# A change to a kernel

A Trainium2 kernel in raw Bass. Each change is traced through the code before it is run; then its result is given, and at the end why.

## The inputs

From the reference program:

~~~python
kernel_name = 'mk_conv_attn_hybrid_d2_conv_nchw128_r2_bd0cf8'
~~~

The reference program's inputs, by name, type and shape:

~~~text
x: float32 [16, 64, 56, 56]
L0_conv_w2: float32 [64, 64, 1, 3]
L0_conv_p6w: float32 [1, 64, 7, 1]
L0_conv_w7: float32 [64, 1, 1, 5]
L0_conv_w8: float32 [64, 1, 5, 5]
L0_conv_p9w: float32 [1, 1, 7, 64]
L1_attn_mask: bool [4, 2048]
L1_attn_wq_w: float32 [1024, 64]
L1_attn_wq_b: float32 [1024]
L1_attn_wk_w: float32 [1024, 64]
L1_attn_wk_b: float32 [1024]
L1_attn_wv_w: float32 [1024, 64]
L1_attn_wv_b: float32 [1024]
L1_attn_dense_w: float32 [64, 1024]
L1_attn_dense_b: float32 [64]
L1_ffn_gate_w: float32 [32, 64]
L1_ffn_gate_b: float32 [32]
L1_ffn_weight1: float32 [32, 65, 256]
L1_ffn_weight2: float32 [32, 257, 64]
~~~

## The kernel

This version passes the check below. Parts that the changes do not touch are left out, as marked.

~~~python
import math
import concourse.bass as bass
from concourse import mybir
from contextlib import ExitStack
F32, F16, BF16 = mybir.dt.float32, mybir.dt.float16, mybir.dt.bfloat16
ALU = mybir.AluOpType
ACT = mybir.ActivationFunctionType
AX = mybir.AxisListType
P = 128
IMAGES, C, H, W = 16, 64, 56, 56
S = H * W
PAIRS = IMAGES // 2
HEADS = 16
FEAT = HEADS * C
NCHUNK = FEAT // P
ROWS = 8
PIX = ROWS * W
NPIX = S // PIX
TILES = (S + P - 1) // P
LAST = S - (TILES - 1) * P
GROUP = 2 * PIX // P
GROUPS = [(g, min(GROUP, TILES - g)) for g in range(0, TILES, GROUP)]
NG = len(GROUPS)
SUB = PIX // 2
COLGROUP = 8
STEPS = 2 * NPIX
# ... lines 27 to 50 left out
HALVES = (slice(0, C), slice(C, P))
# ... lines 52 to 64 left out
LN_EPS, GN_EPS, DEN_EPS = 1e-5, 1e-5, 1e-5
# ... lines 66 to 72 left out
    def __init__(self, sem, per_pair, setup=0, unit=1):
        self.sem, self.per, self.setup, self.unit = sem, per_pair, setup, unit
    def first(self, n):
        return self.sem, n * self.unit
    def at(self, pair, n):
        return self.sem, pair * (self.per * self.unit) + (self.setup + n) * self.unit
    def after(self, n):
        return self.sem, (self.setup + PAIRS * self.per + n) * self.unit
def program(nc, x, w2, p6w, w7, w8, p9w, wq_w, wq_b, wk_w, wk_b, wv_w, wv_b, dense_w, dense_b,
# ... lines 82 to 84 left out
    with ctx:
        ctx.enter_context(nc.allow_non_contiguous_dma(reason="small weights"))
        def sb(name, shape, dtype=F32):
            return ctx.enter_context(nc.sbuf_tensor(name, shape, dtype))
# ... lines 89 to 93 left out
        def g_window(row, col, rows):
            at = 4 + row * PITCH + col
            return G[:, at:at + rows * PITCH].rearrange("p (h w) -> p h w", w=PITCH)[:, :, 0:W]
        T2 = arena[:, S + GSIZE:].rearrange("p (h w) -> p h w", w=PADW2)
        QSIZE = NCHUNK * PIX
        region = sb("region", [P, COLS * P + 2 * S])
        Q = [region[:, i * QSIZE:(i + 1) * QSIZE].rearrange("p (c n) -> p c n", n=PIX) for i in range(3)]
# ... lines 101 to 104 left out
        KT = region[:, QSIZE + 4 * FEAT:QSIZE + 7 * FEAT].rearrange("p (b f) -> p b f", b=3)
        LG = region[0:C, COLS * P:COLS * P + S]
        WT = region[:, COLS * P:COLS * P + TILES * C].rearrange("p (t e) -> p t e", e=C)
        EW = region[0:C, COLS * P + S:COLS * P + 2 * S]
        Y = sb("Y", [P, S])
        un2 = sb("un2", [P, TILES * P])
        UN = {1: un1.rearrange("p (g c) -> p g c", c=C),
              2: un2[:, :].rearrange("p (g c) -> p g c", c=C)}
        UT = {1: un1.rearrange("p (t c) -> p t c", c=P), 2: un2[:, :].rearrange("p (t c) -> p t c", c=P)}
        SQ = sb("SQ", [P, 2 * GROUP, C])
        UHL = sb("UHL", [P, 2 * TILES, 2, C], F16)
        plane = sb("plane", [P, S])
        UTS = [plane[:, i * S // 2:(i + 1) * S // 2].bitcast(F16) for i in range(2)]
        U2 = plane[:, :]
        small = sb("small", [P, S])
        MW = [small[:, i * FEAT:(1 + i) * FEAT].rearrange("p (c o) -> p c o", o=P) for i in range(2)]
        KK = [small[:, 2 * FEAT + i * NCHUNK * STRIP:2 * FEAT + (i + 1) * NCHUNK * STRIP]
              .rearrange("p (c m) -> p c m", m=STRIP) for i in range(2)]
        uhl = UHL[:, :, :, :].rearrange("p g s c -> p (g s c)")
        L2 = uhl.bitcast(F32)[0:C, 0:S]
        PRODUCT = [uhl.bitcast(F32)[:, i * 2 * PIX:(i + 1) * 2 * PIX] for i in range(3)]
        EQ = sb("EQ", [P, 2, 2, PIX])
        WKH, WKL, WQH, WQL = (sb(n, [P, FEAT], F16) for n in ("WKH", "WKL", "WQH", "WQL"))
        BD = sb("BD", [P, HEADS, P + 2])
        D7 = sb("D7", [P, C])
# ... lines 130 to 149 stand in the diff
        W7C = sb("W7C", [P, 5])
        DBC = sb("DBC", [P, 1])
        GBC = sb("GBC", [C, 1])
        EPS = sb("EPS", [P, 1])
        NEG1 = sb("NEG1", [P, 1])
        BS = sb("BS", [P, NPIX, 6])
        MV = sb("MV", [P, 8])
        ST = sb("ST", [P, 2, 4, 2 * GROUP])
        MX = sb("MX", [C, 12])
        ps = {a: ctx.enter_context(nc.psum_tensor(f"ps_{a}", [P, 512 * (2 if a in "ABC" else 1)], F32))
              for a in "ABCDE"}
        turn = [0]
        def misc():
            turn[0] += 1
            return "ABC"[turn[0] % 3]
        def front_uses(first=0):
            return [(("t2", n), misc()) for n in range(first, NPIX)]
        def back_uses(routing):
            uses = [(("ucol", g), misc()) for g in range(len(COLGROUPS))]
            uses += [("t3", "D")]
            uses += [(("wt", g), misc()) for g in range(2)] if routing else []
            uses += [("t3t", misc())] + ([("pool", "E")] if routing else [])
            for g in range(NG):
                uses += [(("conv", g), misc())]
                uses += [(("yt", g - 1), misc())] if g in (1, 2) else []
                uses += [(("uts", i, 0), misc()) for i in range(2)] if g == 2 else []
            return uses
        def pair_uses(last):
# ... lines 178 to 188 left out
            for j in range(ALL_SLOTS):
# ... lines 190 to 193 left out
                uses += [(("dsum", (j - SUM_LAG) // 4), "E")] if slot_of_step(j, SUM_LAG) else []
# ... lines 195 to 202 left out
        final_uses += [(("add", q, n), "ABC"[(q * NPIX + n) % 3]) for q in range(PAIRS) for n in range(NPIX)]
# ... lines 204 to 220 left out
        class Here:
# ... lines 222 to 227 left out
            def area(self, key):
                return ps[order[self.span, key][0]]
# ... lines 230 to 244 left out
            def empty(self, key):
                return emptied_s[order[self.span, key][0]].sem, 1
# ... lines 247 to 250 left out
        def passed(eng):
            eng.sem_inc(waits_passed.sem, 1)
        loaded = signal("loaded", setup=1, unit=16 * 26)
        zeroed = signal("zeroed", setup=1)
        vstep = signal("vstep", per_pair=VLOOP, setup=VSETUP)
# ... lines 256 to 277 left out
        gstep = signal("gstep", 3 * STEPS)
        split_ready = signal("split_ready", STEPS)
# ... lines 280 to 317 left out
        lower, upper = slice(0, C), slice(C, P)
        ew = slice(COLS * P + S, COLS * P + 2 * S)
# ... lines 320 to 327 left out
        def _(sp):
            loads = [(IDN[:], ident_c), (AVG[:], avg_c), (CST[:], cst_c), (CS[:], cs_c)]
# ... lines 330 to 333 left out
            for i in range(2):
                half = slice(i * C, (i + 1) * C)
# ... lines 336 to 351 left out
            def pair_of_images(here):
                pair = here.pair
                for w in here.all_before():
                    sp.wait_ge(*w)
                    passed(sp)
# ... lines 357 to 361 left out
                passed(sp)
# ... lines 363 to 391 left out
            last_load(4)
            for w in end.all_emptied([("eo", 0), ("eo", 1)]):
                sp.wait_ge(*w)
            sp.dma_start(o_keep, EO).then_inc(o_stored.sem, 16)
            sp.wait_ge(*o_stored.after(1))
            sp.wait_ge(*od_zeroed.after(1))
            o_v = o_keep.rearrange("(q i) e o -> i e q o", i=2)
            for first, half in ((0, C), (2, 0), (4, C), (6, 0)):
                for i in range(2):
                    at, qs = half + i * EXPERTS, slice(first, first + 2)
                    sp.dma_start(OD[at:at + EXPERTS, qs, i * C:(i + 1) * C],
                                 o_v[i][:, qs]).then_inc(od_loaded.sem, 16)
            for k in range(PAIRS):
                b, n = last_buffer(k)
                q = LAST_ORDER[k]
                for w in end.all_emptied([("add", k, n) for n in range(NPIX)]):
                    sp.wait_ge(*w)
                sp.dma_start(out_v[q * P:(q + 1) * P, :], LT[b]).then_inc(last_out[b].sem, 16)
                if 2 <= k < PAIRS - BACK + 1:
                    last, turns = last_buffer(k - 1)
                    sp.wait_ge(*last_out[last].after(turns))
                    last_load(k - 1 + BACK)
            for b in range(1 + BACK):
                sp.wait_ge(*last_out[b].after(sum(last_buffer(k)[0] == b for k in range(PAIRS))))
        @block.gpsimd
# ... lines 417 to 423 stand in the diff
            pool.memset(ST[:, :, :, :], 1.0).then_inc(zeroed.sem, 1)
            pool.memset(arena[:, S:], 0.0)
            pool.memset(small[:, 2 * FEAT:], 0.0)
            for u in (region, un2):
                pool.memset(u[:, (TILES - 1) * P:TILES * P], 0.0)
            pool.memset(PT[:, :, :], 1.0).then_inc(zeroed.sem, 1)
            pool.wait_ge(*loaded.first(1))
            def pair_of_images(here):
                pair = here.pair
                for k in range(KTILES):
                    i, t = divmod(k, TILES)
                    if i == 0 and t % GROUP == 0:
                        pool.wait_ge(*un1_ready.at(pair, t // GROUP + 1))
                    if k >= 3:
                        pool.wait_ge(*products_done(k - 3, here))
                    r = tile_rows(t)
                    pool.tensor_tensor(
                        out=UA[0:r, k % 3], op=ALU.mult,
                        in0=UN[1][0:r, 2 * t + i:2 * t + i + 1, :].broadcast_to([r, 2, C]),
                        in1=CS[0:r, t, :].unsqueeze(2).broadcast_to([r, 2, C]),
                    ).then_inc(ua_ready.sem, 1)
                def tap_sum(m):
                    cut = slice(m % POOL_UNITS * 2 * PIX, (m % POOL_UNITS + 1) * 2 * PIX)
                    if m >= POOL_UNITS:
                        pool.wait_ge(*pool_taps.at(pair + 1, m - POOL_UNITS + 1))
                        passed(pool)
                    pool.wait_ge(*product_ready.at(pair + 1, m + 1))
                    pool.tensor_tensor(out=X[:, cut], in0=X[:, cut], in1=PRODUCT[m % 3],
                                       op=ALU.add).then_inc(pool_taps.sem, 1)
                def split(s):
                    pool.wait_ge(*recip_ready.at(pair, s + 1))
                    if s >= 2:
# ... lines 456 to 474 stand in the diff
                    if here.span == "loop" and POOL_LAG <= j < POOL_LAG + POOL_PIECES:
                        tap_sum(j - POOL_LAG)
            with pool.Fori(0, PAIRS - 1) as pair:
                pair_of_images(Here("loop", pair))
            pair_of_images(Here("last", PAIRS - 1))
            pool.wait_ge(*Here("last").emptied("pool"))
            pool.memset(OD, 0.0).then_inc(od_zeroed.sem, 1)
        @block.scalar
        def _(act):
            act.wait_ge(*zeroed.first(1))
            act.wait_ge(*loaded.first(1))
            def group_norm(here):
                act.wait_ge(*here.filled("gvar"))
                act.activation(MV[:, 6:7], here.area("gvar")[:, 0:1], ACT.Sqrt, bias=EPS[:, 0:1])\
                    .then_inc(*here.empty("gvar"))
            def front(here, chunks):
                for n in chunks:
                    key = ("t2", n)
                    act.wait_ge(*here.filled(key))
                    act.activation(T2[:, 3 + n * ROWS:3 + (n + 1) * ROWS, 2:2 + W],
                                   here.area(key)[:, 0:PIX].rearrange("p (h w) -> p h w", w=W),
                                   ACT.Copy).then_inc(*here.empty(key))
            def tokens(here, which, g):
                key, (t, m) = ({1: "yt", 2: "yt2"}[which], g), GROUPS[g]
                act.wait_ge(*here.filled(key))
# ... lines 500 to 504 left out
                ins.then_inc(*here.empty(key))
# ... lines 506 to 515 left out
            def split_tokens(here, g):
                for i in range(2):
# ... lines 518 to 520 left out
                    act.activation(UTS[i][:, t * P:t * P + n], here.area(key)[:, 0:512].bitcast(F16)[:, 0:n],
                                   ACT.Copy).then_inc(*here.empty(key))
            def routing_weights(here):
                for g in range(2):
# ... lines 525 to 531 left out
                    ins.then_inc(*here.empty(key))
            def back(here, pair, routing):
                for g, (j, m) in enumerate(COLGROUPS):
                    key = ("ucol", g)
                    act.wait_ge(*here.filled(key))
                    act.activation(UCOL[0:HALFP, j:j + m, :],
                                   here.area(key)[0:HALFP, 0:m * P].rearrange("p (j c) -> p j c", c=P),
                                   ACT.Copy).then_inc(*here.empty(key))
# ... lines 540 to 563 left out
            def products_out(here, i):
                for b in range(1 + i):
# ... lines 566 to 568 left out
                    act.activation(AT[i][:, b * wide:(b + 1) * wide], here.area(key)[:, 0:wide], ACT.Copy)\
                        .then_inc(*here.empty(key))
            def pair_of_images(here):
# ... lines 572 to 591 left out
                for j in range(ALL_SLOTS):
                    if j < SLOTS:
                        key = ("qp", *divmod(j, 4))
                        act.wait_ge(*here.filled(key))
                        act.activation(EQ[:, j % 2], here.area(key)[:, :]
                                       .rearrange("p (c n) -> p c n", c=2)[:, :, 0:PIX],
# ... lines 598 to 607 left out
                for g, (t, m) in enumerate(GROUPS):
                    key, n = ("u2", g), min(S - t * P, m * P)
                    act.wait_ge(*here.filled(key))
                    act.activation(U2[:, t * P:t * P + n], here.area(key)[:, 0:n], ACT.Copy)\
                        .then_inc(*here.empty(key))
                for n in range(NPIX):
                    key = ("lg", n)
                    act.wait_ge(*here.filled(key))
                    act.activation(LG[:, n * PIX:(n + 1) * PIX], here.area(key)[0:C, 0:PIX], ACT.Identity,
                                   bias=GBC[:, 0:1]).then_inc(*here.empty(key))
# ... lines 618 to 632 left out
            act.activation(HID, end.area("hid")[:, :].rearrange("p (a e b) -> p a e b", a=2, b=IMAGES),
                           ACT.Gelu).then_inc(*end.empty("hid"))
        @block.vector
        def _(dve):
            links = [0]
            now = [vstep.first]
            def link(ins):
                links[0] += 1
                ins.then_inc(vstep.sem, 1)
                dve.wait_ge(*now[0](links[0]))
            for a in "DE":
                dve.sem_inc(emptied_s[a].sem, 1)
            dve.wait_ge(*zeroed.first(1))
            dve.wait_ge(*loaded.first(1))
            for n, one in (("k", 1.0), ("q", 1.0), ("v", 0.0)):
                w = WNAT[n]
                link(dve.tensor_copy(ST[:, 0, 0, 0:NCHUNK], w[:, :, 0, C - 1]))
                link(dve.tensor_tensor(out=w[:, :, 0, :], in0=w[:, :, 0, :], op=ALU.subtract,
                                       in1=ST[:, 0, 0, 0:NCHUNK].unsqueeze(2).broadcast_to([P, NCHUNK, C])))
                link(dve.tensor_scalar(w[:, :, 0, C - 1], WB[n], one, None, ALU.add))
                dve.tensor_copy(w[:, :, 1, :], w[:, :, 0, :]).then_inc(prepared.sem, 1)
            for k in range(3):
                for i in range(2):
                    half = slice(i * C, (i + 1) * C)
                    link(dve.tensor_copy(W2B[half, k, i, :], W2N[half, :, k]))
            dve.tensor_copy(IDH[:, :], IDN[:, :]).then_inc(prepared.sem, 1)
            link(dve.tensor_scalar(P9T[:, :, :], P9N, CORR_SCALE, None, ALU.mult))
            for half in HALVES:
                link(dve.tensor_scalar(D7[half, :], IDN[half, half], W7C[half, 2:3], None, ALU.mult))
                link(dve.tensor_tensor(
                    out=DIAG[half], op=ALU.mult,
                    in0=IDN[half, half].unsqueeze(1).broadcast_to([C, DIAGONALS, C]),
# ... lines 665 to 678 stand in the diff
            link(dve.tensor_copy(BD[:, :, P], IDN[:, C - 1:C].broadcast_to([P, HEADS])))
            link(dve.tensor_copy(BD[:, :, P + 1], IDN[:, P - 1:P].broadcast_to([P, HEADS])))
            start = Here("setup")
            for n, hi, lo in (("wk", WKH, WKL), ("wq", WQH, WQL)):
                dve.wait_ge(*start.filled(n))
                link(dve.tensor_copy(hi[:, :], start.area(n)[:, :]))
                dve.tensor_tensor(out=lo[:, :], in0=start.area(n)[:, :], in1=hi[:, :], op=ALU.subtract)\
                    .then_inc(*start.empty(n))
            dve.wait_ge(*start.filled("wd"))
            dve.tensor_copy(WDT, start.area("wd")[:, 0:NCHUNK * C].rearrange("p (c o) -> p c o", o=C))\
                .then_inc(*start.empty("wd"))
            dve.wait_ge(*start.filled("vd"))
            for s in range(2):
                vd = start.area("vd")[:, s * 512:(s + 1) * 512].rearrange("p (h j r) -> p h j r", h=8, r=TURN)
                for j in range(STRIPS):
                    at = j * STRIP
                    link(dve.tensor_copy(BD[0:C, s:HEADS:2, at:at + TURN], vd[0:C, :, j]))
                    ins = dve.tensor_copy(BD[C:P, s:HEADS:2, at + TURN:at + STRIP], vd[C:P, :, j])
            ins.then_inc(*start.empty("vd"))
            dve.wait_ge(*start.filled("w2"))
            dve.tensor_copy(W2T[:, :, :], start.area("w2")[:, 0:3 * P].rearrange("p (k o) -> p k o", k=3))\
                .then_inc(*start.empty("w2"))
            dve.wait_ge(*start.filled("gw"))
            dve.tensor_copy(GWT[:, :], start.area("gw")[:, 0:C]).then_inc(*start.empty("gw"))
            dve.wait_ge(*zeroed.first(2))
            def group_norm(pair, n):
                if n == 0:
                    dve.wait_ge(*x_loaded.at(pair, 1))
                dve.bn_stats(out=BS[:, n, :], in_=X[:, n * PIX:(n + 1) * PIX]).then_inc(stats.sem, 1)
                if n == NPIX - 1:
                    dve.wait_ge(*stats.at(pair, NPIX))
                    passed(dve)
                    dve.bn_aggr(out=MV[:, 0:2], in_=BS[:, :, :]).then_inc(gn_mean.sem, 1)
            def group_norm_variance(here):
                dve.wait_ge(*here.filled("gmean"))
                link(dve.tensor_copy(MV[:, 2:3], here.area("gmean")[:, 0:1]))
                link(dve.tensor_tensor(out=MV[:, 3:4], in0=MV[:, 0:1], in1=MV[:, 2:3], op=ALU.subtract))
                link(dve.tensor_tensor(out=MV[:, 4:5], in0=MV[:, 3:4], in1=MV[:, 3:4], op=ALU.mult))
                dve.tensor_tensor(out=MV[:, 5:6], in0=MV[:, 4:5], in1=MV[:, 1:2], op=ALU.add)\
                    .then_inc(*here.empty("gmean"))
            def group_norm_apply(here):
                dve.wait_ge(*here.emptied("gvar"))
                link(dve.reciprocal(MV[:, 7:8], MV[:, 6:7]))
                dve.tensor_scalar(g_window(4, 0, H), X.rearrange("p (h w) -> p h w", w=W),
                                  MV[:, 2:3], MV[:, 7:8], ALU.subtract, ALU.mult).then_inc(g_ready.sem, 1)
            piece = [0]
            def depthwise(here, pair, count, limit=PIECES):
                first = here.span == "setup"
                end = min(piece[0] + count, FIRST_PIECES if first else limit)
                for m in range(piece[0], end):
# ... lines 729 to 745 left out
                    rows = min(2 * ROWS, H - row)
                    if which == 8:
                        window, w = g_window(row + 2 * (k // 5), 2 * (k % 5) - 4, rows), W8C
                    else:
                        window, w = T2[:, row + 3:row + rows + 3, k:k + W], W7C
# ... lines 751 to 753 left out
                    chunk = X[:, row * W:(row + rows) * W].rearrange("p (h w) -> p h w", w=W)
                    dve.scalar_tensor_tensor(out=chunk, in0=window, scalar=w[:, k:k + 1], in1=chunk,
                                             op0=ALU.mult, op1=ALU.add).then_inc(taps_done.sem, 1)
                piece[0] = end
            def taps(here):
                dve.wait_ge(*here.filled("t3"))
                t3 = here.area("t3")[:, 0:4 * C].rearrange("p (i c) -> p i c", i=4)
                link(dve.tensor_copy(OS[:, 0, 0:3 * C], here.area("t3")[:, C:4 * C]))
                for i in range(4):
                    k = 3 - i
                    ins = dve.scalar_tensor_tensor(out=L10[:, k, :], in0=t3[:, i, :], scalar=P6[:, k:k + 1],
                                                   in1=P9T[:, k, :], op0=ALU.mult, op1=ALU.mult)
                link(ins)
                dve.tensor_tensor(out=L10[:, 3, :], in0=L10[:, 3, :], in1=D7[:, :], op=ALU.add)\
                    .then_inc(*here.empty("t3"))
                dve.wait_ge(*here.filled("t3t"))
                for i in range(1, 4):
                    k = 3 + i
                    ins = dve.scalar_tensor_tensor(
                        out=L10[:, k, :], in0=here.area("t3t")[:, (i - 1) * C:i * C], scalar=P6[:, k:k + 1],
                        in1=P9T[:, k, :], op0=ALU.mult, op1=ALU.mult)
                ins.then_inc(*here.empty("t3t"))
            def conv_residual(here, pair, g):
                key, (parts, rows) = ("conv", g), CONV_PARTS[g]
# ... lines 778 to 781 left out
                for b, row in enumerate(parts):
                    cut = slice(row * W, (row + rows) * W)
                    for i in range(2):
                        ins = dve.tensor_tensor(
                            out=Y[HALVES[i], cut], in0=here.area(key)[HALVES[i ^ b], i * 512:i * 512 + rows * W],
                            in1=X[HALVES[i], cut], op=ALU.add)
                ins.then_inc(*here.empty(key))
            def norm_part(here, which, sums, g, part):
# ... lines 790 to 792 left out
                if part == 0:
                    dve.wait_ge(*here.emptied(({1: "yt", 2: "yt2"}[which], g)))
                    link(dve.tensor_reduce(out=st[:, 0], in_=u, axis=AX.X, op=ALU.add))
                    link(dve.tensor_scalar(st[:, 3], st[:, 0], 1.0 / C, None, ALU.mult))
                elif part == 1:
                    link(dve.tensor_tensor(out=u, in0=u, in1=st[:, 3].unsqueeze(2).broadcast_to([P, 2 * m, C]),
                                           op=ALU.subtract))
                elif part == 2:
                    link(dve.tensor_tensor(out=SQ[:, 0:2 * m, :], in0=u, in1=u, op=ALU.mult))
                else:
                    dve.tensor_reduce(out=st[:, 1], in_=SQ[:, 0:2 * m, :], axis=AX.X, op=ALU.add)\
# ... lines 804 to 807 left out
            def norm_scale(which, std, pair, g):
# ... lines 809 to 812 left out
                link(dve.reciprocal(st[:, 3], st[:, 2]))
                return dve.tensor_tensor(out=u, in0=u, op=ALU.mult,
                                         in1=st[:, 3].unsqueeze(2).broadcast_to([P, 2 * m, C]))
            def norm1_scale(pair, g):
                t, m = GROUPS[g]
                link(norm_scale(1, ln1_std, pair, g))
# ... lines 819 to 825 left out
            def routing(here):
                for w in here.all_emptied([("lg", n) for n in range(NPIX)]):
                    dve.wait_ge(*w)
                passed(dve)
                if here.span == "loop":
                    dve.wait_ge(*pool_taps.at(here.pair + 1, POOL_PIECES))
                    passed(dve)
                link(dve.max(out=MX[:, 0:8], in_=LG))
                dve.tensor_scalar(MX[:, 8:9], MX[:, 0:1], -1.0, None, ALU.mult).then_inc(lmax_ready.sem, 1)
                dve.match_replace(out=L2, in_to_replace=MX[:, 0:8], in_values=LG, imm_value=LOW)\
                    .then_inc(l2_ready.sem, 1)
            def shares(here):
                dve.wait_ge(*exp_ready.at(here.pair, 2))
                link(dve.tensor_tensor(out=EW, in0=EW, in1=L2, op=ALU.subtract))
                link(dve.reciprocal(MX[:, 10:11], MX[:, 9:10]))
                dve.tensor_scalar(EW, EW, MX[:, 10:11], None, ALU.mult).then_inc(w_ready.sem, 1)
            def pooled(here):
# ... lines 843 to 847 left out
                ins.then_inc(*here.empty("pool"))
# ... lines 849 to 869 left out
            def k_features(here, k):
# ... lines 871 to 875 left out
                    dve.wait_ge(*products_done(k - 3, here))
                dve.scalar_tensor_tensor(out=KT[0:r, k % 3], in0=E[0:r, k % 2], scalar=1.0,
                                         in1=here.area(key)[0:r, :], op0=ALU.min, op1=ALU.max)\
                    .then_inc(*here.empty(key))
            def head_matrices(here, i):
                for g in range(2):
                    key = ("m", i, g)
                    dve.wait_ge(*here.filled(key))
                    m = here.area(key)[:, :].rearrange("p (c n) -> p c n", n=256)
                    dve.tensor_copy(MW[i][:, 4 * g:4 * g + 4, :], m[:, :, 0:P])
                    for hh in range(2):
                        for cs in range(2):
                            half = slice(hh * C, (hh + 1) * C)
                            ins = dve.tensor_copy(KK[i][half, 4 * g:4 * g + 4, cs * TURN + 2 * g + hh],
                                                  m[half, :, P + cs])
                    ins.then_inc(*here.empty(key))
            def q_features(here, s, cc):
                n, key = 4 * s + cc, ("qp", s, cc)
                dve.wait_ge(*eq_ready.at(here.pair, n + 1))
                if s >= 3:
                    dve.wait_ge(*(here.filled(("out", s - 3)) if cc == 3
                                  else q_used.at(here.pair, 3 * (s - 3) + cc + 1)))
                dve.scalar_tensor_tensor(
                    out=Q[s % 3][:, 2 * cc:2 * cc + 2, :], in0=EQ[:, cc % 2], scalar=1.0,
                    in1=here.area(key)[:, :].rearrange("p (c n) -> p c n", c=2)[:, :, 0:PIX],
# ... lines 901 to 911 stand in the diff
                dve.tensor_tensor(out=DS[:, :], in0=here.area(("den", s))[:, 0:PIX],
                                  in1=CST[:, n * PIX:(n + 1) * PIX], op=ALU.mult)\
# ... lines 914 to 920 stand in the diff
                if s >= 1:
                    dve.wait_ge(*split_ready.at(here.pair, s))
                dve.reciprocal(RR[:, 1], RR[:, 0]).then_inc(recip_ready.sem, 1)
            def out_parts(here, s):
                n = s // 2
                dve.wait_ge(*here.filled(("out", s)))
                dve.tensor_tensor(out=OS[:, s % 2], in0=here.area(("out", s))[:, 0:PIX],
                                  in1=CST[:, n * PIX:(n + 1) * PIX], op=ALU.mult)\
                    .then_inc(*here.empty(("out", s)))
            def out_residual(here, n):
                cut = slice(n * PIX, (n + 1) * PIX)
                dve.wait_ge(*here.filled(("fold", n)))
                dve.scalar_tensor_tensor(out=Y[:, cut], in0=here.area(("fold", n))[:, 0:PIX],
                                         scalar=DBC[:, 0:1], in1=Y[:, cut], op0=ALU.add, op1=ALU.add)\
                    .then_inc(*here.empty(("fold", n)))
            def pair_of_images(here):
                pair = here.pair
                conv = here.span == "loop"
                for k in range(KTILES):
                    k_features(here, k)
                    for g in (2, 3):
                        if 0 <= k - SUM_TILES[g] < 4:
                            norm_part(here, 1, ln1_sums, g, k - SUM_TILES[g])
                    if k in SCALE_TILES:
                        norm1_scale(pair, SCALE_TILES.index(k))
                    if k in SPLIT_TILES:
# ... lines 947 to 995 left out
            assert links[0] == VSETUP, links[0]
# ... lines 997 to 1006 left out
            for g in range(2):
                dve.wait_ge(*end.filled(("eo", g)))
                dve.tensor_copy(EO[:, 16 * g:16 * g + 16, :],
                                end.area(("eo", g))[0:IMAGES, :].rearrange("p (e o) -> p e o", o=C))\
                    .then_inc(*end.empty(("eo", g)))
            for k in range(PAIRS):
# ... lines 1013 to 1015 left out
                for n in range(NPIX):
                    key, cut = ("add", k, n), slice(n * PIX, (n + 1) * PIX)
                    dve.wait_ge(*end.filled(key))
                    dve.tensor_tensor(out=LT[b][:, cut], in0=end.area(key)[:, 0:PIX], in1=LT[b][:, cut],
                                      op=ALU.add).then_inc(*end.empty(key))
        @block.tensor
        def _(pe):
# ... lines 1023 to 1025 left out
            for m, (n, w) in enumerate((("wk", "k"), ("wq", "q"))):
                pe.wait_ge(*prepared.first(m + 1))
                for c in range(NCHUNK):
                    ins = pe.transpose(start.area(n)[:, c * P:(c + 1) * P],
                                       WNAT[w][:, c].rearrange("p s d -> p (s d)"), IDN[:, :])
                ins.then_inc(*start.fill(n))
            for c in range(NCHUNK):
                ins = pe.transpose(start.area("wd")[:, c * C:(c + 1) * C], DN[:, c * P:(c + 1) * P], IDN[0:C, 0:C])
# ... lines 1034 to 1037 left out
            for h in range(HEADS):
                c, half = h // 2, slice(h % 2 * C, (h % 2 + 1) * C)
# ... lines 1040 to 1045 left out
            for k in range(3):
                ins = pe.transpose(start.area("w2")[:, k * P:(k + 1) * P],
                                   W2B[:, k].rearrange("p s i -> p (s i)"), IDN[:, :])
            ins.then_inc(*start.fill("w2"))
            pe.wait_ge(*start.room("gw"))
            pe.transpose(start.area("gw")[:, 0:C], GWB, IDN[0:C, 0:C]).then_inc(*start.fill("gw"))
# ... lines 1052 to 1058 left out
            def front(here, pair, chunks):
                for n in chunks:
# ... lines 1061 to 1064 left out
                    for k in range(3):
                        ins = pe.matmul(here.area(key)[:, 0:PIX], W2T[:, k, :],
                                        g_window(4 + n * ROWS, k - 1, ROWS), start=k == 0, stop=k == 2)
                    ins.then_inc(*here.fill(key))
            def correlations(here):
                for g, (j, m) in enumerate(COLGROUPS):
                    key = ("ucol", g)
                    pe.wait_ge(*here.room(key))
                    for a in range(m):
                        at = 4 + 4 * PITCH + j + a
                        ins = pe.transpose(here.area(key)[0:HALFP, a * P:(a + 1) * P],
                                           G[:, at:at + (HALFP - 1) * SPLIT + 1:SPLIT], IDN[:, :])
# ... lines 1077 to 1080 left out
                for j in range(SPLIT):
                    for half in HALVES:
# ... lines 1083 to 1085 left out
            def turned_correlations(here):
                pe.wait_ge(*here.emptied("t3"))
                pe.wait_ge(*here.room("t3t"))
                passed(pe)
                for i in range(3):
                    for half in HALVES:
                        ins = pe.matmul(here.area("t3t")[half, i * C:(i + 1) * C], OS[half, 0, i * C:(i + 1) * C],
                                        IDN[half, half], start=True, stop=True)
                ins.then_inc(*here.fill("t3t"))
            def conv(here, g):
                key, (parts, rows) = ("conv", g), CONV_PARTS[g]
                pe.wait_ge(*here.room(key))
                passed(pe)
                first = here.span == "setup"
                def quarters(weights, window, start, stop):
                    for b, row in enumerate(parts):
                        for i in range(2):
                            ins = pe.matmul(here.area(key)[HALVES[i ^ b], i * 512:i * 512 + rows * W],
                                            weights[HALVES[i]], window(row)[HALVES[i]], start=start, stop=stop)
                    return ins
                for j in range(DIAGONALS if first else 0):
                    k = 25 - DIAGONALS + j
                    quarters(DIAG[:, j, :], lambda row: g_window(row + 2 * (k // 5), 2 * (k % 5) - 4, rows),
                             j == 0, False)
                if g == 0:
                    pe.wait_ge(*here.emptied("t3t"))
                    passed(pe)
                    for w in here.all_emptied([("t2", m) for m in range(NPIX)]):
                        pe.wait_ge(*w)
                    passed(pe)
                for k in range(7):
                    ins = quarters(L10[:, k, :], lambda row: T2[:, row + k:row + k + rows, 2:2 + W],
                                   k == 0 and not first, k == 6)
                ins.then_inc(*here.fill(key))
            def to_tokens(here, which, g):
                key, (t, m) = ({1: "yt", 2: "yt2"}[which], g), GROUPS[g]
                pe.wait_ge(*here.room(key))
                passed(pe)
                for a in range(m):
                    r, at = tile_rows(t + a), (t + a) * P
                    ins = pe.transpose(here.area(key)[0:r, a * P:(a + 1) * P], Y[:, at:at + r], IDN[:, :])
                ins.then_inc(*here.fill(key))
            def split_tokens(here, pair, g):
                pe.wait_ge(*u_split.at(pair, g + 1))
                for i in range(2):
                    key, (t, m) = ("uts", i, g), GROUPS[g]
                    pe.wait_ge(*here.room(key))
                    passed(pe)
# ... lines 1134 to 1139 left out
            def routing_weights(here):
                pe.wait_ge(*w_ready.at(here.pair, 1))
                for g in range(2):
                    key = ("wt", g)
                    pe.wait_ge(*here.room(key))
                    passed(pe)
                    for t in range(16 * g, min(16 * g + 16, TILES)):
                        r = tile_rows(t)
                        ins = pe.transpose(here.area(key)[0:r, t % 16 * C:(t % 16 + 1) * C],
                                           EW[:, t * P:t * P + r], IDN[0:C, 0:C])
# ... lines 1150 to 1159 left out
            def back(here, pair, routing):
# ... lines 1161 to 1166 left out
                for g in range(NG):
                    conv(here, g)
                    if g in (1, 2):
                        for w in here.all_emptied([("conv", m) for m in range(g)]):
                            pe.wait_ge(*w)
                        passed(pe)
# ... lines 1173 to 1175 left out
            def k_project(here, k):
# ... lines 1177 to 1182 left out
                for n in range(2):
                    cut = slice(n * 512, (n + 1) * 512)
# ... lines 1185 to 1206 left out
            def head_matrices(here, i):
                for b in range(1 + i):
                    pe.wait_ge(*here.emptied(("kv", i, b)))
                for g in range(2):
                    key = ("m", i, g)
                    pe.wait_ge(*here.room(key))
                    for h in range(8 * g, 8 * g + 8):
                        c = h // 2 % 4
                        half = slice(h % 2 * C, (h % 2 + 1) * C)
# ... lines 1216 to 1218 left out
            def q_project(here, s, cc):
                n, i = divmod(s, 2)
                key = ("qp", s, cc)
                pe.wait_ge(*here.room(key))
                for a in range(2):
                    c = 2 * cc + a
                    for m, w in enumerate((WQH, WQL)):
                        ins = pe.matmul(here.area(key)[:, a * 512:a * 512 + PIX], w[:, c * P:(c + 1) * P],
                                        UTS[i][:, n * PIX:(n + 1) * PIX], start=m == 0, stop=m == 1)
                ins.then_inc(*here.fill(key))
            def q_denominators(here, s, g):
                key, i = ("den", s), s % 2
                if g == 0:
                    pe.wait_ge(*here.room(key))
                    if s < 2:
                        for w in here.all_emptied([("m", i, 0), ("m", i, 1)]):
                            pe.wait_ge(*w)
                        passed(pe)
                for w in here.all_emptied([("qp", s, 2 * g), ("qp", s, 2 * g + 1)]):
                    pe.wait_ge(*w)
                for j in range(STRIPS):
                    c = STRIPS * g + j
                    ins = pe.matmul(here.area(key)[j * STRIP:(j + 1) * STRIP, 0:PIX], KK[i][:, c, :],
                                    Q[s % 3][:, c, :], start=g == 0, stop=g == 1)
                if g == 1:
                    ins.then_inc(*here.fill(key))
            def q_sums(here, s):
# ... lines 1246 to 1267 stand in the diff
                if cc == 0:
                    pe.wait_ge(*here.room(key))
                pe.wait_ge(*here.emptied(("rb", s, cc)))
                for c in (2 * cc, 2 * cc + 1):
                    ins = pe.matmul(here.area(key)[:, 0:PIX], MW[i][:, c, :], Q[s % 3][:, c, :],
                                    start=c == 0, stop=c == NCHUNK - 1)
                if cc == 3:
                    ins.then_inc(*here.fill(key))
                else:
                    ins.then_inc(q_used.sem, 1)
            def q_fold(here, n):
                key = ("fold", n)
                pe.wait_ge(*here.emptied(("out", 2 * n + 1)))
                pe.wait_ge(*here.room(key))
                for i in range(2):
                    ins = pe.matmul(here.area(key)[i * C:(i + 1) * C, 0:PIX], FOLD[:, :], OS[:, i],
                                    start=True, stop=True)
                ins.then_inc(*here.fill(key))
            def pair_of_images(here):
                pair = here.pair
                for w in here.all_before():
                    pe.wait_ge(*w)
                for k in range(KTILES + 2):
                    if k < KTILES:
                        k_project(here, k)
# ... lines 1293 to 1324 left out
                for g, (t, m) in enumerate(GROUPS):
# ... lines 1326 to 1328 left out
                    passed(pe)
                    for a in range(m):
                        r = tile_rows(t + a)
                        ins = pe.transpose(here.area(key)[:, a * P:a * P + r], UT[2][0:r, t + a, :],
                                           IDN[0:r, 0:r])
# ... lines 1334 to 1336 left out
                for n in range(NPIX):
                    key = ("lg", n)
                    pe.wait_ge(*here.room(key))
                    pe.matmul(here.area(key)[0:C, 0:PIX], GWT[:, :], U2[:, n * PIX:(n + 1) * PIX],
# ... lines 1341 to 1358 left out
                for a in range(2):
                    col = (a * EXPERTS + e) * IMAGES
                    ins = pe.matmul(end.area("hid")[:, col:col + IMAGES], W1S[:, e, a * P:(a + 1) * P],
                                    PT[:, e, :], start=True, stop=True)
            ins.then_inc(*end.fill("hid"))
            pe.wait_ge(*end.emptied("hid"))
            pe.wait_ge(*ones_ready.after(1))
            pe.wait_ge(*w2_loaded.after(1))
            for g in range(2):
                key = ("eo", g)
                pe.wait_ge(*end.room(key))
                for e in range(16 * g, 16 * g + 16):
                    dst = end.area(key)[0:IMAGES, e % 16 * C:(e % 16 + 1) * C]
                    for a in range(2):
                        pe.matmul(dst, HID[:, a, e, :], W2S[:, a, e, :], start=a == 0, stop=False)
                    ins = pe.matmul(dst, ONES, B2S[:, e, :], start=False, stop=True)
                ins.then_inc(*end.fill(key))
            pe.wait_ge(*od_loaded.after(1))
            for k in range(PAIRS):
                b = last_buffer(k)[0]
                for due in LDUE[k]:
                    source, turns = last_buffer(due)
                    pe.wait_ge(*last_w[source - 1].after(turns))
                for n in range(NPIX):
                    key = ("add", k, n)
                    pe.wait_ge(*end.room(key))
# ... lines 1385 to 1391 stand in the diff
        "L1_attn_wq_b", "L1_attn_wk_w", "L1_attn_wk_b", "L1_attn_wv_w", "L1_attn_wv_b", "L1_attn_dense_w",
        "L1_attn_dense_b", "L1_ffn_gate_w", "L1_ffn_gate_b", "L1_ffn_weight1", "L1_ffn_weight2"]
def shape_constants():
    import numpy as np
    ident = np.eye(P, dtype=np.float32)
    channel = np.arange(P)
    avg = np.where(channel[:, None] // 2 == channel[None, :] // 2, 0.5, 0.0).astype(np.float32)
    pos = (np.float32(1.57) * np.arange(S, dtype=np.float32) / np.float32(S)).astype(np.float32)
    cos, sin = np.cos(pos).astype(np.float32), np.sin(pos).astype(np.float32)
    turn = np.arange(P)[:, None] % STRIP < TURN
    cst = np.where(turn, cos[None, :], sin[None, :]).astype(np.float32)
    padded = np.zeros((2, TILES * P), np.float32)
    padded[0, :S], padded[1, :S] = cos, sin
    cs = np.ascontiguousarray(padded.reshape(2, TILES, P).transpose(2, 1, 0))
    return {"ident": ident, "avg": avg, "cst": cst, "cs": cs}
def kernel(**inputs):
    import numpy as np
    import concourse.bacc as bacc
    from concourse.bass_utils import run_bass_kernel_spmd
    nc = bacc.Bacc("TRN2", target_bir_lowering=False, num_devices=1,
                   dynamic_dma_scratch_size=2048)
    arrays, args = {}, []
    for name in _INS:
        arrays[name] = np.ascontiguousarray(inputs[name])
    arrays.update(shape_constants())
# ... lines 1417 to 1425 left out
~~~

## The check

Each version is built for the chip and then run in the instruction-level simulator with its race detector on. The run must end, and the outputs must be finite and agree with the reference within bounds. A version can fail by a data race, a semaphore race, a deadlock, NaN or inf, wrong values, a read of memory that it has not written, or a refusal by the build. The simulator fills memory that was never written with NaN and refuses most reads of bytes that still belong to an earlier tile.

## Change 1, to the kernel above

~~~diff
--- before.py
+++ after.py
@@ -130,20 +130,22 @@
         W2T = sb("W2T", [P, 3, P])
         P9T = sb("P9T", [P, 7, C])
         L10 = sb("L10", [P, 7, C])
-        SELB = sb("SELB", [96, 2, HEADS, C], BF16)
+        SELB = sb("SELB", [P, HEADS, C], BF16)
         CST = sb("CST", [P, S])
         CS = sb("CS", [P, TILES, 2])
         IDN = sb("IDN", [P, P])
         IDH = sb("IDH", [P, P], F16)
         AVG = sb("AVG", [P, P])
-        SEL = sb("SEL", [P, 2, 3, 2, HEADS])
+        SEL = sb("SEL", [P, C])
+        MASK = sb("MASK", [P, 2])
+        HEADROW = sb("HEADROW", [P, HEADS])
         FOLD = sb("FOLD", [P, C])
         GWT = sb("GWT", [P, C])
         UA = sb("UA", [P, 3, 2, C])
         DS = sb("DS", [P, PIX])
         OS = sb("OS", [P, 2, PIX])
-        RR = sb("RR", [96, 3, SUB])
-        RS3 = sb("RS3", [96, 2, SUB], BF16)
+        RR = sb("RR", [P, 3, SUB])
+        RS3 = sb("RS3", [P, 2, SUB], BF16)
         PT = sb("PT", [C + 1, EXPERTS, IMAGES])
         P6 = sb("P6", [P, 7])
         W8C = sb("W8C", [P, 25])
@@ -417,7 +419,7 @@
         def _(pool):
             pool.memset(W2B, 0.0)
             pool.memset(GWB, 0.0)
-            pool.memset(SEL[:, :, :, :, :], 0.0)
+            pool.memset(SEL[:, :], 0.0)
             pool.memset(EPS[:, :], GN_EPS)
             pool.memset(NEG1[:, :], -1.0)
             pool.memset(BD[:, :, :], 0.0)
@@ -456,19 +458,16 @@
                         pool.wait_ge(*here.filled(("rb", s - 2, 3)))
                     passed(pool)
                     parts = RS3[:, s % 2]
-                    pool.tensor_copy(parts, RR[:, 1]).then_inc(gstep.sem, 1)
+                    pool.tensor_scalar(parts, RR[:, 1], MASK[:, 0:1], None, ALU.mult).then_inc(gstep.sem, 1)
                     pool.wait_ge(*gstep.at(pair, 3 * s + 1))
                     pool.tensor_tensor(out=RR[:, 2], in0=RR[:, 1], in1=parts,
                                        op=ALU.subtract).then_inc(gstep.sem, 1)
                     pool.wait_ge(*gstep.at(pair, 3 * s + 2))
                     passed(pool)
-                    pool.tensor_copy(parts[32:64], RR[32:64, 2])
-                    pool.tensor_copy(parts[64:96], RR[64:96, 2]).then_inc(gstep.sem, 1)
+                    pool.tensor_scalar(parts, RR[:, 2], MASK[:, 1:2], None, ALU.mult).then_inc(gstep.sem, 1)
                     pool.wait_ge(*gstep.at(pair, 3 * s + 3))
-                    pool.tensor_tensor(out=parts[64:96], in0=RR[64:96, 2], in1=parts[64:96],
+                    pool.tensor_tensor(out=parts, in0=RR[:, 2], in1=parts,
                                        op=ALU.subtract).then_inc(split_ready.sem, 1)
-                    pool.wait_ge(*split_ready.at(pair, s + 1))
-                    passed(pool)
                 for j in range(SLOTS + POOL_LAG):
                     if slot_of_step(j, RECIP_LAG + 1):
                         split((j - RECIP_LAG - 1) // 4)
@@ -665,14 +664,16 @@
                     in1=W8C[half, 25 - DIAGONALS:].unsqueeze(2).broadcast_to([C, DIAGONALS, C])))
             rows_of_heads = IDN[:, :].rearrange("p (c a g h) -> p a g c h", a=2, g=TURN // 2, h=2)
             for m in range(3):
-                rows = slice(32 * m, 32 * m + 32)
-                for j in range(2):
-                    at = 32 * m + HEADS * j
-                    link(dve.tensor_copy(SELB[rows, j], IDN[rows, at:at + HEADS].unsqueeze(2)
-                                         .broadcast_to([32, HEADS, C])))
-                    link(dve.tensor_tensor(out=SEL[:, j, m, j, :].rearrange("p (g c h) -> p g c h", g=2, h=2),
-                                           in0=rows_of_heads[:, 0, 0:2], in1=rows_of_heads[:, 1, 0:2],
-                                           op=ALU.add))
+                link(dve.tensor_tensor(out=SEL[:, m * HEADS:(m + 1) * HEADS]
+                                       .rearrange("p (g c h) -> p g c h", g=2, h=2),
+                                       in0=rows_of_heads[:, 0, 0:2], in1=rows_of_heads[:, 1, 0:2],
+                                       op=ALU.add))
+            parts_of_rows = IDN[:, :].rearrange("p (j m h) -> p h j m", j=2, m=4)
+            link(dve.tensor_reduce(out=HEADROW[:, :], in_=parts_of_rows[:, :, :, 0:3], axis=AX.XY, op=ALU.add))
+            link(dve.tensor_copy(SELB[:, :, :], HEADROW[:, :].unsqueeze(2).broadcast_to([P, HEADS, C])))
+            for m in range(2):
+                rows = IDN[:, :].rearrange("p (j r) -> p j r", j=2)[:, :, (m + 1) * HEADS:3 * HEADS]
+                link(dve.tensor_reduce(out=MASK[:, m:m + 1], in_=rows, axis=AX.XY, op=ALU.add))
             turns = IDN[:, :].rearrange("p (j a r) -> p j a r", a=2, r=TURN)
             link(dve.tensor_tensor(out=FOLD[:, :].rearrange("p (j r) -> p j r", r=TURN),
                                    in0=turns[:, :, 0], in1=turns[:, :, 1], op=ALU.add))
@@ -901,11 +902,11 @@
                     op0=ALU.min, op1=ALU.max).then_inc(*here.empty(key))
             def q_scale(here, s, cc):
                 key = ("rb", s, cc)
-                q = Q[s % 3][:, 2 * cc:2 * cc + 2, :]
+                q = Q[s % 3][:, 2 * cc:2 * cc + 2, :].rearrange("p c (j n) -> p c j n", j=2)
+                rows = here.area(key)[:, :].rearrange("p (j n) -> p j n", j=2)[:, :, 0:PIX]
                 dve.wait_ge(*here.filled(key))
-                dve.tensor_tensor(out=q, in0=q, op=ALU.mult,
-                                  in1=here.area(key)[:, :].rearrange("p (c n) -> p c n", c=2)[:, :, 0:PIX])\
-                    .then_inc(*here.empty(key))
+                dve.tensor_tensor(out=q, in0=q, in1=rows.rearrange("p j (c n) -> p c j n", c=2),
+                                  op=ALU.mult).then_inc(*here.empty(key))
             def den_parts(here, s):
                 n = s // 2
                 dve.wait_ge(*here.filled(("den", s)))
@@ -914,7 +915,7 @@
                     .then_inc(*here.empty(("den", s)))
             def den_guard(here, s):
                 dve.wait_ge(*here.filled(("dsum", s)))
-                dve.tensor_scalar(RR[:, 0], here.area(("dsum", s))[0:96, 0:SUB], DEN_EPS, None, ALU.add)\
+                dve.tensor_scalar(RR[:, 0], here.area(("dsum", s))[:, 0:SUB], DEN_EPS, None, ALU.add)\
                     .then_inc(*here.empty(("dsum", s)))
             def den_reciprocal(here, s):
                 dve.wait_ge(*here.emptied(("dsum", s)))
@@ -1246,22 +1247,21 @@
                 key = ("dsum", s)
                 pe.wait_ge(*here.emptied(("den", s)))
                 pe.wait_ge(*here.room(key))
+                passed(pe)
                 for j in range(2):
-                    ins = pe.matmul(here.area(key)[0:96, 0:SUB],
-                                    SEL[:, j].rearrange("p m d h -> p (m d h)"),
-                                    DS[:, j * SUB:(j + 1) * SUB], start=j == 0, stop=j == 1)
+                    ins = pe.matmul(here.area(key)[HALVES[j], 0:SUB], SEL[:, :],
+                                    DS[:, j * SUB:(j + 1) * SUB], start=True, stop=True)
                 ins.then_inc(*here.fill(key))
             def q_broadcast(here, s, cc):
                 key = ("rb", s, cc)
                 pe.wait_ge(*split_ready.at(here.pair, s + 1))
                 pe.wait_ge(*here.room(key))
-                for a in range(2):
-                    c = 2 * cc + a
-                    for j in range(2):
-                        at = a * 512 + j * SUB
-                        ins = pe.matmul(here.area(key)[:, at:at + SUB],
-                                        SELB[:, j, 2 * c:2 * c + 2, :].rearrange("p h c -> p (h c)"),
-                                        RS3[:, s % 2], start=True, stop=True)
+                passed(pe)
+                for a, j in ((0, 0), (0, 1), (1, 0), (1, 1)):
+                    c, at = 2 * cc + a, j * 512 + a * SUB
+                    ins = pe.matmul(here.area(key)[:, at:at + SUB],
+                                    SELB[HALVES[j], 2 * c:2 * c + 2, :].rearrange("p h c -> p (h c)"),
+                                    RS3[HALVES[j], s % 2], start=True, stop=True)
                 ins.then_inc(*here.fill(key))
             def q_output(here, s, cc):
                 key, i = ("out", s), s % 2
@@ -1385,7 +1385,7 @@
                     pe.matmul(end.area(key)[:, 0:PIX], OD[:, LAST_ORDER[k], :],
                               LFULL[b][:, n * PIX:(n + 1) * PIX], start=True, stop=True)\
                         .then_inc(*end.fill(key))
-VSETUP = 63
+VSETUP = 58
 VLOOP = 53
 LOW = -3.0e38
 _INS = ["x", "L0_conv_w2", "L0_conv_p6w", "L0_conv_w7", "L0_conv_w8", "L0_conv_p9w", "L1_attn_wq_w",
~~~

### Trace

1. Hunks in order.
 - Allocations: SELB becomes [128,16,64] BF16 and SEL [128,64]; MASK [128,2] and HEADROW [128,16] are new; RR and RS3 grow from 96 to 128 partitions.
 - Pool setup: the SEL memset takes a 2-D index.
 - Pool `split`: two masked `tensor_scalar` ops replace copies, the last subtract covers all rows, and the trailing wait on `split_ready` with its `passed` goes.
 - DVE setup: SEL, HEADROW, SELB and MASK are built anew.
 - `q_scale`: new view of the two-bank "rb" area.
 - `den_guard`: reads 128 rows of bank E.
 - PE `q_sums` and `q_broadcast`: new tiles, plus a `passed(pe)` in each.
 - VSETUP goes from 63 to 58.

2. Space. SELB falls from 2·16·64·2 = 4096 to 2048 bytes per partition and SEL from 768 to 256. MASK adds 8 and HEADROW 64. RR and RS3 keep their bytes per partition. The total shrinks.

3. Link count. The old loop had 3·2·2 = 12 links. The new code has 3 (SEL), 1 (HEADROW), 1 (SELB) and 2 (MASK) = 7. 63 − 5 = 58, so `assert links[0] == VSETUP` is consistent with the edit.

4. Row layout. `q_denominators` places c = STRIPS·g + j for g in 0..1 with 8 chunks, so STRIPS = 4, STRIP = 32, TURN = 16. `rows_of_heads` is [p, 2, 8, 4, 2]; `[:, 0, 0:2]` is [p,2,4,2], matching SEL's 16 columns split as g=2, c=4, h=2. SEL columns 16m..16m+15 for m = 0,1,2 hold the head sums, and columns 48..63 keep the memset's zero. The memset precedes the ST memset that raises `zeroed`, which DVE awaits through `zeroed.first(1)` before writing. `q_sums` then yields row 64j + 16m + h: j the pixel half, m the copy.

5. Are all 128 rows of the dsum area written before `den_guard` reads them? For j=0 the matmul writes partitions 0..63, for j=1 partitions 64..127, each with 224 columns. Rows 48..63 and 112..127 receive 0, plus DEN_EPS gives 1e-5, and the reciprocal is about 1e5: finite. Each half begins with start=True and covers its own two quadrants, so neither clears the other's bits. They are column tiles with K=128 sharing a bank, which the Trainium skill's PSUM page allows for disjoint partitions. The increment is on the second; the TensorE page states matmuls complete in program order.

6. Selection constants. `parts_of_rows` is [p, 16, 2, 4] with m cut to 0:3. Reducing XY gives HEADROW[p,h] = 1 where p mod 16 = h and (p mod 64) < 48, else 0. SELB copies it over 64 columns; 0 and 1 are exact in BF16. MASK[:,0] sums columns 16..47 of each half: 1 for m = 1,2. MASK[:,1] sums 32..47: 1 for m = 2. Both results are [P,1] or [P,16], fitting their outputs. Every DVE write sits in `link`, which waits for its completion, so SELB reads a finished HEADROW.

7. Does the masked split give hi, mid, lo? Take r = RR[:,1].
 - Op 1, times MASK0: 0, hi, hi, 0 for m = 0..3.
 - Op 2: RR[:,2] = r, r−hi, r−hi, r.
 - Op 3, times MASK1: 0, 0, mid, 0.
 - Op 4: hi, mid, r−hi−mid, and bf16(1e5) in m = 3.
 The m = 3 rows meet SELB rows that are zero, and 0·1e5 = 0. The broadcast sums hi + mid + lo as required, with no NaN source.

8. Ordering inside `split`. Increments of gstep per split remain three: op 1, op 2, op 3, against `signal("gstep", 3 * STEPS)` with STEPS = 14. Waits at 3s+1, 3s+2 and 3s+3 stand before ops 2, 3 and 4; s=0 uses 1,2,3, s=7 uses 22,23,24, s=13 uses 40,41,42. Op 4 in place reads and writes the same elements of `parts`. MASK is an fp32 [P,1] SBUF operand, and the operands stay out of PSUM as GpSimd needs.

9. The removed wait on `split_ready.at(pair, s + 1)`: can split s+1 overwrite RR[:,2] while op 4 of split s still reads it? Split s+1 first awaits `recip_ready.at(pair, s + 2)`. That reciprocal follows `dve.wait_ge(*split_ready.at(here.pair, s))` with s replaced by s+1, which needs op 4 of split s complete. Closed for s = 0..12. Across pairs, `den_reciprocal` with s=0 has no such wait. DVE reaches it after the former pair's `q_scale(13, 3)`, whose `here.filled(key)` needs `q_broadcast`, which needs `split_ready` at 14. The order holds there too.

10. RS3 reuse. For s ≥ 2 op 1 waits for `here.filled(("rb", s - 2, 3))`, raised by the final broadcast matmul, which covers both row halves by program-order completion. For s = 0,1 of a new pair the DVE chain of step 9 includes rb(13,3) filled. Other Pool work after a split, such as `tap_sum` on X and PRODUCT or the next pair's products into UA, touches none of these bytes.

11. `q_broadcast` puts half j at at = 512j + 224a: (0,0)→0, (0,1)→512, (1,0)→224, (1,1)→736. Two row tiles, partitions 0..63 and 64..127, may run concurrently, and the PSUM page warns that different row tiles may not write one bank at once. Here row tile 0 writes bank 0 and row tile 64 writes bank 1 exclusively; each ends at 448 columns. The second start=True in a bank clears bits only, and nothing accumulates after it. Weights and moving operand both start at partition 64j, K = 64, M = 128. `conv` pairs row half i with bank i·512 in the same manner.

12. `q_scale` reads index 512j + 224c + n against Q element (c, 224j + n). With a the chunk within the pair, this equals the layout of step 11. The access has free dims 2, 2, 224: three, the count SEL's own add uses, and the Trainium skill names the tensor_tensor layout as three 3-D patterns. One input only is in PSUM.

13. Do the constants reach their readers? PE reads SEL after `here.emptied(("den", s))`, raised by DVE after setup. SELB and MASK come behind `recip_ready`, also from DVE after setup. The new `passed(pe)` only adds increments; `waits_passed` has no printed wait, though not every line is visible.

14. Weighing. No fault was found in values, counts, banks or order. The riskiest new access is the row-tiled broadcast into two banks, closed by `j * 512 + a * SUB`; next is the dropped Pool wait, closed by `split_ready.at(here.pair, s)` in `den_reciprocal`. The remaining doubt is a builder rule on the Pool `tensor_scalar` or an omitted user of the reshaped buffers. The forecast is a pass.

Verdict before the run: it passes the check (chance of passing: 87 in 100).

### Result

The version passed the check. It also gave the right result on a Trainium2 chip.

## Why change 1 passed

A near version failed with a data race:

~~~text
PsumBankConflict: PSUM bank conflict (core 0): PE WRITE(ps_C) and the earlier PE WRITE(ps_C) both use PSUM bank 5, partitions 0-31, and nothing orders them: the earlier instruction is PE instruction #873 and engine PE is only synchronized with PE instructions through #859. PSUM collision: two Tensor Engine matmuls from different row tiles (stationary operands at SBUF partitions 64 and 0, tiling mode 64x128) write the same PSUM bank quadrant (partitions 0-127 and 0-127) without ordering. The PE array runs different row tiles of one tiling mode concurrently; on trn2 this is NRT error 1004 (PSUM_COLLISION) at 4 or more fp32 columns per matmul and silently wrong sums at 1-2 columns.
[cut]
~~~

From that version to this one:

~~~diff
--- before.py
+++ after.py
@@ -903,9 +903,9 @@
             def q_scale(here, s, cc):
                 key = ("rb", s, cc)
-                q = Q[s % 3][:, 2 * cc:2 * cc + 2, :]
+                q = Q[s % 3][:, 2 * cc:2 * cc + 2, :].rearrange("p c (j n) -> p c j n", j=2)
+                rows = here.area(key)[:, :].rearrange("p (j n) -> p j n", j=2)[:, :, 0:PIX]
                 dve.wait_ge(*here.filled(key))
-                dve.tensor_tensor(out=q, in0=q, op=ALU.mult,
-                                  in1=here.area(key)[:, :].rearrange("p (c n) -> p c n", c=2)[:, :, 0:PIX])\
-                    .then_inc(*here.empty(key))
+                dve.tensor_tensor(out=q, in0=q, in1=rows.rearrange("p j (c n) -> p c j n", c=2),
+                                  op=ALU.mult).then_inc(*here.empty(key))
             def den_parts(here, s):
                 n = s // 2
@@ -1258,6 +1258,6 @@
                 pe.wait_ge(*here.room(key))
                 passed(pe)
-                for a, j in ((0, 0), (1, 1), (1, 0), (0, 1)):
-                    c, at = 2 * cc + a, a * 512 + j * SUB
+                for a, j in ((0, 0), (0, 1), (1, 0), (1, 1)):
+                    c, at = 2 * cc + a, j * 512 + a * SUB
                     ins = pe.matmul(here.area(key)[:, at:at + SUB],
                                     SELB[HALVES[j], 2 * c:2 * c + 2, :].rearrange("p h c -> p (h c)"),
~~~

The riskiest access is the broadcast in `q_broadcast`. `SELB[HALVES[j], ...]` and `RS3[HALVES[j], s % 2]` start at partition 0 or 64, so the four matmuls use two row tiles, and nothing orders them with each other. The PSUM page of the Trainium skill says that different row tiles may not write one bank at the same time; the message gives the rule for the same bank quadrant and for row tiles of one tiling mode.

`c, at = 2 * cc + a, j * 512 + a * SUB` keeps it. Row tile 0 writes columns 0 and 224, in the first bank; row tile 64 writes 512 and 736, in the second. `q_scale` reads that layout back through `(j n)` and then `(c n)`.

The near version used `a * 512 + j * SUB` in the order (0,0), (1,1), (1,0), (0,1), giving starts 0, 736, 512, 224. Each bank then received both row tiles. The message names `ps_C`, bank 5, and stationary operands at partitions 64 and 0. The pair is likely (1,1) at 736 and (1,0) at 512, if bank 5 is the second bank of `ps_C`.

The kernel before the change also put both `j` in one bank, but its operands all began at partition 0 on 96 rows, so there was one row tile.

The trace in hindsight. Step 11 decided it: its starts 0, 512, 224 and 736 recount correctly, and it applies the row-tile rule to each bank. Step 12 confirms that the reader follows the new layout. The doubt in step 14 about a builder rule on the Pool `tensor_scalar` is settled, since the version built, passed and was right on the chip; so is the doubt about an omitted user of the reshaped buffers, as far as that run exercises it. Step 13's remark on `waits_passed` rested partly on left-out lines.

To carry over. When a matmul's contraction is split into row halves that start at partitions 0 and 64, list the PSUM bank and partitions of every output by row tile: unordered matmuls of different row tiles of one tiling mode need different banks where they write the same partition quadrants. Then check that the reader's view follows the new placement.
